# Masked memory attention, then a normalised LoRA-expert feed-forward layer, with residuals

A Trainium2 kernel in Tile, and a series of changes to it. Each change is traced through the code, then its result is given.

The kernel walks 32 pairs of 128-row tiles of `x`; each pair reads a masked memory through softmax attention, adds the result in place, is normalised, and passes through a weight matrix plus a top-2 LoRA term. `start` and `first_joint` handle the first pairs, and each later `quad(u)` finishes the products of pairs `u` and `u + 1` while it prepares attention for pairs up to `u + 4`. The weight products use Winograd-style block sums: operand sums on the Vector engine, matmuls into six `pp` PSUM banks, and Vector adds back into `xts`. The Scalar engine does statistics, exponentials and PSUM copies, the SP queue does loads and stores, and rows to be transposed cross a six-slot `ring`. `manual_schedule` keeps PE, Vector, Scalar and SP in code order, and a tile's slot is handed on when all accessors of its former owner are done.

## The inputs

The reference program's inputs, by name, type and shape:

~~~text
x: float32 [8, 1024, 1024]
ctx_2048: float32 [8, 64, 1024]
mask_BxS2_bk0: bool [8, 64]
L0_ffn_weight: float32 [1024, 1024]
L0_ffn_lora_A: float32 [8, 16, 1024]
L0_ffn_lora_B: float32 [8, 1024, 16]
L0_ffn_router_w: float32 [8, 1024]
~~~

## The kernel

This version passes the check below.

~~~python
import math
from contextlib import ExitStack
import concourse.bass as bass
import concourse.tile as tile
from concourse import mybir
from concourse.bass import ts
from concourse.masks import make_identity
from concourse._compat import with_exitstack
F32 = mybir.dt.float32
U32 = mybir.dt.uint32
U8 = mybir.dt.uint8
AF = mybir.ActivationFunctionType
ALU = mybir.AluOpType
AX = mybir.AxisListType
P = 128
EPS = 1e-5
NEG = 1e30
SCALING = 2.0
@with_exitstack
def kernel_body(
    ctx: ExitStack,
    tc: tile.TileContext,
    x: bass.AP,
    mem: bass.AP,
    mask: bass.AP,
    w_t: bass.AP,
    ar_t: bass.AP,
    lb: bass.AP,
    out: bass.AP,
):
    nc = tc.nc
    B, S, D = x.shape
    M = mem.shape[1]
    O = w_t.shape[1]
    ER = lb.shape[0]
    E = ar_t.shape[1] - ER
    R = ER // E
    KD = D // P
    HB = 512
    NH = O // HB
    NT = B * S // P
    TPB = S // P
    QD = D // 4
    NB = 32
    xf = x.rearrange("b s d -> (b s) d")
    of = out.rearrange("b s d -> (b s) d")
    memf = mem.rearrange("b m d -> (b m) d")
    NP = NT // 2
    NQ = NP // 2
    PPB = TPB // 2
    KH = KD // 2
    HK = KH // 2
    HH = HB // 2
    const = ctx.enter_context(tc.tile_pool(name="const", bufs=1))
    xpool = ctx.enter_context(tc.tile_pool(name="xpool", bufs=5))
    ring = ctx.enter_context(tc.tile_pool(name="ring", bufs=6))
    turned = ctx.enter_context(tc.tile_pool(name="turned", bufs=2))
    sums = ctx.enter_context(tc.tile_pool(name="sums", bufs=1))
    memp = ctx.enter_context(tc.tile_pool(name="memp", bufs=2))
    small = ctx.enter_context(tc.tile_pool(name="small", bufs=1))
    dram = ctx.enter_context(tc.tile_pool(name="dram", bufs=3, space=bass.MemoryType.DRAM))
    ps_at = ctx.enter_context(tc.tile_pool(name="ps_at", bufs=1, space=bass.MemoryType.PSUM))
    ps_rt = ctx.enter_context(tc.tile_pool(name="ps_rt", bufs=1, space=bass.MemoryType.PSUM))
    ps_pp = ctx.enter_context(tc.tile_pool(name="ps_pp", bufs=6, space=bass.MemoryType.PSUM))
    mm, tt = nc.tensor.matmul, nc.vector.tensor_tensor
    def bank_of(name: str):
        return ps_pp.tile([P, HB], F32, tag="pp", name=name)
    def load_blocked(dst, rows):
        v = rows.rearrange("(t i) d -> i t d", i=NB)
        for q in range(4):
            nc.sync.dma_start(
                out=dst[q * NB : (q + 1) * NB], in_=v[:, :, q * QD : (q + 1) * QD]
            )
    def transpose_blocked(dst, src):
        nc.vector.transpose(
            dst.rearrange("p k (t i) -> p t k i", i=NB),
            src.rearrange("p t (k i) -> p t k i", i=NB),
        )
    xts, xss, mems = {}, {}, {}
    def load_xs(u: int):
        xss[u] = []
        for r in range(2):
            xs = ring.tile([P, 4, QD], F32, tag="ring", name=f"xs_{u}_{r}")
            load_blocked(xs, xf[(2 * u + r) * P : (2 * u + r + 1) * P, :])
            xss[u].append(xs)
    def load_xt(u: int):
        xts[u] = xpool.tile([P, 2, D], F32, tag="xt", name=f"xt_{u}")
        v = xf[2 * u * P : (2 * u + 2) * P, :].rearrange("(j p) d -> p j d", p=P)
        for r in (0, 1) if u < 2 else (slice(0, 2),):
            nc.sync.dma_start(out=xts[u][:, r, :], in_=v[:, r, :])
    def load_mem(b: int, halves=(0, 1)):
        if b not in mems:
            mems[b] = memp.tile([2 * M, D], F32, tag="mem", name=f"mem_{b}")
        for h in halves:
            nc.sync.dma_start(out=mems[b][h * M : (h + 1) * M, :], in_=mem[b])
    art_sb = const.tile([P, KD, ER + E], F32, name="art_sb")
    art_v = ar_t.rearrange("(q k i) c -> q i k c", q=4, i=NB)
    wt_v = w_t.rearrange("(q k i) o -> q i k o", q=4, i=NB)
    blk = {}
    def load_w(kh: int, oh: int):
        w = const.tile([P, KH, HB], F32, name=f"w{kh + 1}{oh + 1}")
        for q in range(4):
            nc.sync.dma_start(
                out=w[q * NB : (q + 1) * NB, :, :],
                in_=wt_v[q][:, kh * KH : (kh + 1) * KH, ts(oh, HB)],
            )
        blk[kh + 1, oh + 1] = w
    load_xt(0)
    load_mem(0, (0,))
    mask_u8 = const.tile([P, B, M], U8, name="mask_u8")
    nc.sync.dma_start(
        out=mask_u8.rearrange("p b m -> p (b m)"),
        in_=mask.rearrange("b m -> (b m)").partition_broadcast(P),
    )
    load_mem(0, (1,))
    for q in range(4):
        nc.sync.dma_start(out=art_sb[q * NB : (q + 1) * NB, :, :], in_=art_v[q])
    load_xt(1)
    load_w(0, 0)
    load_w(1, 1)
    load_w(0, 1)
    lb_sb = const.tile([ER, O], F32, name="lb_sb")
    nc.sync.dma_start(out=lb_sb, in_=lb)
    load_w(1, 0)
    load_xs(2)
    load_xt(2)
    ident = const.tile([P, P], F32, name="ident")
    make_identity(nc, ident)
    eps_sb = const.tile([P, 2], F32, name="eps_sb")
    nc.gpsimd.memset(eps_sb[:, 0:1], EPS)
    nc.gpsimd.memset(eps_sb[:, 1:2], EPS * D)
    iota_e = const.tile([P, 2, E], F32, name="iota_e")
    for e in range(E):
        nc.gpsimd.memset(iota_e[:, :, e : e + 1], float(e))
    biases, valids = {}, {}
    def mask_bias(b: int):
        biases[b] = memp.tile([P, M], F32, tag="bias", name=f"bias_{b}")
        nc.vector.tensor_copy(biases[b], mask_u8[:, b, :])
        valids[b] = memp.tile([P, 1], F32, tag="valid", name=f"valid_{b}")
        nc.vector.tensor_reduce(valids[b], biases[b], AX.X, ALU.max)
        nc.vector.tensor_scalar(biases[b], biases[b], NEG, -NEG, ALU.mult, ALU.add)
    def keep_warm(count: int, src):
        idle = bank_of("idle")
        n = src.shape[-1]
        for _ in range(count):
            mm(idle[:, :n], ident, src, start=True, stop=True)
    def row_stats(mv, src, name: str, parts: int = P):
        st = small.tile([P, D // HB, 6], F32, tag="st", name=f"st_{name}")
        for c in range(D // HB):
            nc.vector.bn_stats(st[:parts, c, :], src[:, ts(c, HB)])
        nc.vector.bn_aggr(mv, st[:parts])
    sts, stds = {}, {}
    def x_sums(u: int):
        sm = small.tile([P, 2, 1], F32, tag="sm", name=f"sm_{u}")
        nm = small.tile([P, 2, 1], F32, tag="nm", name=f"nm_{u}")
        for r in range(2):
            nc.scalar.activation(
                nowhere, xts[u][:, r, :], AF.Identity, accum_out=sm[:, r, :]
            )
        nc.scalar.mul(nm, sm, -1.0 / D)
        stds[u] = nm
    def x_squares(u: int):
        ss = small.tile([P, 2, 1], F32, tag="ss", name=f"ss_{u}")
        for r in range(2):
            nc.scalar.activation(
                nowhere, xts[u][:, r, :], AF.Square, bias=stds[u][:, r, :],
                accum_out=ss[:, r, :],
            )
        stds[u] = ss
    def x_root(u: int):
        ss = stds[u]
        stds[u] = small.tile([P, 2, 1], F32, tag="std_att", name=f"std_att{u}")
        nc.scalar.activation(stds[u], ss, AF.Sqrt, bias=eps_sb[:, 1:2])
    def x_stats(u: int):
        x_sums(u)
        x_squares(u)
        x_root(u)
    xmv = {}
    def x_stats_vector(u: int, r: int):
        if r == 0:
            xmv[u] = small.tile([P, 2, 2], F32, tag="mv_att", name=f"mv_att{u}", bufs=2)
        row_stats(xmv[u][:, r, :], xts[u][:, r, :], f"att{u}_{r}")
    def x_std(u: int):
        mv = xmv.pop(u)
        stds[u] = small.tile([P, 2, 1], F32, tag="std_att", name=f"std_att{u}")
        nc.scalar.activation(
            stds[u], mv[:, :, 1:2], AF.Sqrt, bias=eps_sb[:, 1:2], scale=float(D)
        )
    junk = const.tile([P, D], mybir.dt.bfloat16, name="junk")
    nowhere = junk
    fts = {}
    def f_sums(u: int):
        sm = small.tile([P, 2, 1], F32, tag="smf", name=f"smf_{u}")
        nm = small.tile([P, 2, 1], F32, tag="nmf", name=f"nmf_{u}")
        for r in range(2):
            nc.scalar.activation(
                nowhere, xts[u][:, r, :], AF.Identity, accum_out=sm[:, r, :]
            )
        nc.scalar.mul(nm, sm, -1.0 / D)
        fts[u] = nm
    def f_squares(u: int):
        nm = fts[u]
        ss = small.tile([P, 2, 1], F32, tag="ssf", name=f"ssf_{u}")
        for r in range(2):
            nc.scalar.activation(
                nowhere, xts[u][:, r, :], AF.Square, bias=nm[:, r, :], accum_out=ss[:, r, :]
            )
        fts[u] = nm, ss
    def f_std(u: int):
        nm, ss = fts[u]
        std = small.tile([P, 2, 1], F32, tag="stdf", name=f"stdf_{u}")
        nc.scalar.activation(std, ss, AF.Sqrt, bias=eps_sb[:, 0:1], scale=1.0 / D)
        fts[u] = nm, std
    def f_rows(u: int):
        nm, std = fts.pop(u)
        rstd = small.tile([P, 2, 1], F32, tag="rstdf", name=f"rstdf_{u}")
        nc.vector.reciprocal(rstd, std)
        nmr = small.tile([P, 2, 1], F32, tag="nmrf", name=f"nmrf_{u}")
        tt(nmr, nm, rstd, ALU.mult)
        for r in range(2):
            h = ring.tile([P, D], F32, tag="ring", name=f"h_{u}_{r}")
            hss.setdefault(u, []).append(h)
            nc.scalar.activation(
                h, xts[u][:, r, :], AF.Identity, bias=nmr[:, r, :], scale=rstd[:, r, :]
            )
        norm_send(u)
    def blocked(src):
        return src.rearrange("p (q k i) -> p k q i", q=4, i=NB)
    mcs, mem_ts = {}, {}
    def centre_mem(b: int, chunks: bool):
        m = mems[b]
        if (b, "mv") not in mcs:
            mv = small.tile([P, 2], F32, tag="mv_mem", name=f"mv_mem_{b}", bufs=2)
            row_stats(mv[:M], m[:M], f"mem_{b}", M)
            mcs[b, "mv"] = mv
        mc = ring.tile([P, D], F32, tag="ring", name=f"memc_{b}_{chunks}")
        nc.vector.tensor_scalar(
            mc[:M].rearrange("p (k q i) -> p k q i", q=4, i=NB) if chunks else mc[:M],
            blocked(m[:M]) if chunks else m[:M],
            mcs[b, "mv"][:M, 0:1],
            None,
            ALU.subtract,
        )
        return mc
    def void_mem(b: int):
        nc.scalar.activation(mems[b], mems[b], AF.Identity, scale=valids[b])
    def turn_mem_pe(b: int, chunks: bool):
        mc = centre_mem(b, chunks)
        mt = memp.tile([P, KD, M], F32, tag="memT", name=f"memT_{b}_{chunks}", bufs=1)
        tr = ps_at.tile([P, KD, M], F32, tag="at", name=f"trm_{b}_{chunks}")
        for k in range(KD):
            nc.tensor.transpose(tr[:, k, :], mc[:M, ts(k, P)], ident[:M, :M])
        nc.scalar.copy(mt, tr)
        mem_ts[b, chunks] = mt
    def send_mem(b: int):
        mc = centre_mem(b, False)
        mcs[b] = dram.tile([M, D], F32, tag="md", name=f"md_{b}", bufs=2)
        nc.sync.dma_start(out=mcs[b], in_=mc[:M])
        void_mem(b)
        msr = ring.tile([P, D], F32, tag="ring", name=f"ms_{b}")
        ms = msr[:, : M // NB * QD].rearrange("p (t c) -> p t c", c=QD)
        load_blocked(ms, mcs[b])
        mcs[b, "ms"] = ms
    def turn_mem(b: int):
        mt = memp.tile([P, KD, M], F32, tag="memT", name=f"memT_{b}_True", bufs=1)
        transpose_blocked(mt, mcs[b, "ms"])
        mem_ts[b, True] = mt
    x_ts, scs, ps, pts, ros, hds, hss = {}, {}, {}, {}, {}, {}, {}
    def transpose_pe(parts, src, name: str):
        for c in range(2):
            v = bank_of(f"tr_{name}_{c}").rearrange("p (k i) -> p k i", i=P)
            for k in range(KH):
                nc.tensor.transpose(v[:, k, :], src[:, ts(c * KH + k, P)], ident)
            nc.scalar.copy(parts[c], v)
    def xT_tile(u: int, r: int):
        t = ring.tile([P, KD, P], F32, tag="ring", name=f"xT_{u}_{r}")
        x_ts.setdefault(u, []).append(t)
        return t
    def att_turn_pe(u: int, r: int):
        t = xT_tile(u, r)
        transpose_pe((t[:, :KH, :], t[:, KH:, :]), xts[u][:, r, :], f"x{u}_{r}")
    def att_turn(u: int):
        for r in range(2):
            transpose_blocked(xT_tile(u, r), xss[u][r])
    def att_scores(u: int):
        mt = mem_ts[u // PPB, u > 1]
        sct = ps_at.tile([2 * M, P], F32, tag="at", name=f"sct_{u}")
        for k in range(KD):
            for r in range(2):
                mm(
                    sct[r * M : (r + 1) * M, :], mt[:, k, :], x_ts[u][r][:, k, :],
                    start=(k == 0), stop=(k == KD - 1),
                )
        scs[u] = small.tile([2 * M, P], F32, tag="tp", name=f"scts_{u}", bufs=2)
        nc.scalar.copy(scs[u], sct)
    def att_rstd(u: int):
        sts[u] = small.tile([P, 2, 1], F32, tag="rstd_att", name=f"rstd_att{u}")
        nc.vector.reciprocal(sts[u], stds.pop(u))
    def att_sc(u: int):
        sc = ps_at.tile([P, 2, M], F32, tag="at", name=f"sc_{u}")
        nc.tensor.transpose(sc.rearrange("p j m -> p (j m)"), scs.pop(u), ident)
        scs[u] = sc
    def att_exp(u: int):
        b, rstd, sc = u // PPB, sts.pop(u), scs.pop(u)
        s = small.tile([P, 2, M], F32, tag="s", name=f"s_{u}")
        for r in range(2):
            nc.vector.scalar_tensor_tensor(
                s[:, r, :], sc[:, r, :], rstd[:, r, :], biases[b], ALU.mult, ALU.add
            )
        mx = small.tile([P, 2], F32, tag="mx", name=f"mx_{u}")
        nc.vector.tensor_reduce(mx, s, AX.X, ALU.max, negate=True)
        den = small.tile([P, 2], F32, tag="den", name=f"den_{u}")
        for r in range(2):
            nc.scalar.activation(
                s[:, r, :], s[:, r, :], AF.Exp, bias=mx[:, r : r + 1],
                accum_out=den[:, r : r + 1],
            )
        ps[u] = s, den
    def att_divide(u: int):
        s, den = ps[u]
        rden = small.tile([P, 2], F32, tag="rden", name=f"rden_{u}")
        nc.vector.reciprocal(rden, den)
        tt(s, s, rden.unsqueeze(2).to_broadcast([P, 2, M]), ALU.mult)
        ps[u] = s
    def att_turn_p(u: int):
        ptp = ps_at.tile([2 * M, P], F32, tag="at", name=f"ptp_{u}")
        nc.tensor.transpose(ptp, ps.pop(u).rearrange("p j m -> p (j m)"), ident)
        pts[u] = small.tile([2 * M, P], F32, tag="tp", name=f"pt_{u}", bufs=2)
        nc.scalar.copy(pts[u], ptp)
    def att_readout(u: int):
        m = mems[u // PPB]
        for c in range(NH):
            for r in range(2):
                ro = bank_of(f"ro_{u}_{c}_{r}")
                rows = slice(r * M, (r + 1) * M)
                mm(ro, pts[u][rows, :], m[rows, ts(c, HB)], start=True, stop=True)
                ros[u, c, r] = ro
    def att_add_tile(u: int, r: int):
        for c in range(NH):
            add(u, ros.pop((u, c, r)), r, c)
    def att_add(u: int):
        for r in range(2):
            att_add_tile(u, r)
    nst = {}
    def norm_stats(u: int, r: int, at_once: bool = True):
        mv = small.tile([P, 2], F32, tag=f"mv_ffn{r}", name=f"mv_ffn{u}_{r}")
        row_stats(mv, xts[u][:, r, :], f"ffn{u}_{r}")
        nst[u, r] = mv
        if at_once:
            norm_std(u, r)
    def norm_std(u: int, r: int):
        mv = nst[u, r]
        std = small.tile([P, 1], F32, tag=f"std_ffn{r}", name=f"std_ffn{u}_{r}")
        nc.scalar.activation(std, mv[:, 1:2], AF.Sqrt, bias=eps_sb[:, 0:1])
        nst[u, r] = mv, std
    def norm_rows(u: int, r: int, here: bool):
        mv, std = nst.pop((u, r))
        rstd = small.tile([P, 1], F32, tag=f"rstd_ffn{r}", name=f"rstd_ffn{u}_{r}")
        nc.vector.reciprocal(rstd, std)
        h = ring.tile([P, D], F32, tag="ring", name=f"h_{u}_{r}")
        hss.setdefault(u, []).append(h)
        if here:
            nc.vector.tensor_scalar(
                h.rearrange("p (k q i) -> p k q i", q=4, i=NB), blocked(xts[u][:, r, :]),
                mv[:, 0:1], rstd, ALU.subtract, ALU.mult,
            )
            return
        nmr = small.tile([P, 1], F32, tag=f"nmr{r}", name=f"nmr{u}_{r}")
        nc.vector.scalar_tensor_tensor(nmr, mv[:, 0:1], -1.0, rstd, ALU.mult, ALU.mult)
        nc.scalar.activation(h, xts[u][:, r, :], AF.Identity, bias=nmr, scale=rstd)
    def norm_send(u: int):
        hds[u] = dram.tile([2 * P, D], F32, tag="hd", name=f"hd_{u}")
        hs_in, hss[u] = hss[u], []
        for r in range(2):
            nc.sync.dma_start(out=hds[u][r * P : (r + 1) * P, :], in_=hs_in[r])
        for r in range(2):
            hs = ring.tile([P, 4, QD], F32, tag="ring", name=f"hs_{u}_{r}")
            load_blocked(hs, hds[u][r * P : (r + 1) * P, :])
            hss[u].append(hs)
    has, hbs, pas, axls, axwts, sms = {}, {}, {}, {}, {}, {}
    def h_tiles(u: int):
        has[u] = turned.tile([P, 2, KH, P], F32, tag="hA", name=f"hA_{u}")
        hbs[u] = turned.tile([P, 2, KH, P], F32, tag="hB", name=f"hB_{u}", bufs=3)
    def rt_turn_pe(u: int, r: int):
        if r == 0:
            h_tiles(u)
        transpose_pe((has[u][:, r], hbs[u][:, r]), hss[u][r], f"h{u}_{r}")
    def rt_turn_tile(u: int, r: int):
        if r == 0:
            h_tiles(u)
        half = KH * NB
        for t, c in ((has[u], 0), (hbs[u], half)):
            transpose_blocked(t[:, r], hss[u][r][:, :, c : c + half])
    def rt_turn(u: int):
        for r in range(2):
            rt_turn_tile(u, r)
    def rt_low_rank(u: int):
        for r in range(2):
            rt_low_rank_tile(u, r)
    def rt_low_rank_tile(u: int, r: int):
        if r == 0:
            pas[u] = ps_rt.tile([P, 2, ER + E], F32, tag="rt", name=f"pa_{u}")
        pa = pas[u]
        for k in range(KD):
            h = (has[u] if k < KH else hbs[u])[:, r, k % KH, :]
            mm(pa[:, r, :], h, art_sb[:, k, :], start=(k == 0), stop=(k == KD - 1))
        if r == 1:
            axls[u] = small.tile([P, 2, ER + E], F32, tag="axl", name=f"axl_{u}", bufs=1)
            nc.scalar.copy(axls[u], pas.pop(u))
    def rt_top(u: int):
        axl = axls[u]
        top = small.tile([P, 2, 8], F32, tag="top", name=f"top_{u}")
        idx = small.tile([P, 2, 8], U32, tag="idx", name=f"idx_{u}")
        for r in range(2):
            nc.vector.max(top[:, r, :], axl[:, r, ER : ER + E])
        dl = small.tile([P, 2, 1], F32, tag="dl", name=f"dl_{u}")
        tt(dl, top[:, :, 1:2], top[:, :, 0:1], ALU.subtract)
        e2 = small.tile([P, 2, 1], F32, tag="e2", name=f"e2_{u}")
        nc.scalar.activation(e2, dl, AF.Exp)
        for r in range(2):
            nc.vector.max_index(idx[:, r, :], top[:, r, :], axl[:, r, ER : ER + E])
        idf = small.tile([P, 2, 2], F32, tag="idf", name=f"idf_{u}")
        nc.vector.tensor_copy(idf, idx[:, :, 0:2])
        we = small.tile([P, 2, E], F32, tag="we", name=f"we_{u}")
        we2 = small.tile([P, 2, E], F32, tag="we2", name=f"we2_{u}")
        for t, i in ((we, 0), (we2, 1)):
            tt(t, iota_e, idf[:, :, i : i + 1].to_broadcast([P, 2, E]), ALU.is_equal)
        w1 = small.tile([P, 2, 1], F32, tag="w1", name=f"w1_{u}")
        nc.vector.tensor_scalar(w1, e2, 1.0, None, ALU.add)
        nc.vector.reciprocal(w1, w1)
        w2 = small.tile([P, 2, 1], F32, tag="w2", name=f"w2_{u}")
        tt(w2, w1, e2, ALU.mult)
        for t, w in ((we, w1), (we2, w2)):
            tt(t, t, w.to_broadcast([P, 2, E]), ALU.mult)
        tt(we, we, we2, ALU.add)
        for r in range(2):
            ax_e = axl[:, r, :ER].rearrange("p (e r) -> p e r", r=R)
            tt(ax_e, ax_e, we[:, r, :].unsqueeze(2).to_broadcast([P, E, R]), ALU.mult)
    def rt_turn_low_rank(u: int):
        axl = axls.pop(u)
        trw = ps_rt.tile([ER, 2, P], F32, tag="rt", name=f"trw_{u}")
        for r in range(2):
            nc.tensor.transpose(trw[:, r, :], axl[:, r, :ER], ident)
        axwts[u] = small.tile([ER, 2, P], F32, tag="axwt", name=f"axwt_{u}", bufs=2)
        nc.scalar.copy(axwts[u], trw)
    def block_sums(outs, a11, a12, a21, a22):
        s1, s2, s3, s4 = outs
        def one():
            tt(s1, a21, a22, ALU.add)
            tt(s2, s1, a11, ALU.subtract)
        def two():
            tt(s4, a12, s2, ALU.subtract)
            tt(s3, a11, a21, ALU.subtract)
        return one, two
    def rt_sums(u: int):
        sms[u] = sums.tile([P, 2, KH, P], F32, tag="s14", name=f"s14_{u}", bufs=2)
        s2, s3 = [
            sums.tile([P, 2, HK, P], F32, tag=f"s{i}", name=f"s{i}_{u}").rearrange(
                "p h k i -> p (h k) i"
            )
            for i in (2, 3)
        ]
        outs = sss[u] = sms[u][:, 0], s2, s3, sms[u][:, 1]
        ha, hb = has[u], hbs[u]
        for do in block_sums(outs, ha[:, 0], hb[:, 0], ha[:, 1], hb[:, 1]):
            do()
    sss = {}
    w11, w21, w22, w12 = blk[1, 1], blk[2, 1], blk[2, 2], blk[1, 2]
    t2, t3, t4 = [const.tile([P, KH, HB], F32, name=f"t{i}") for i in (2, 3, 4)]
    t1 = w12
    def weight_sums(*todo):
        for k in range(KH):
            for o, x1, x2, op in todo:
                tt(o[:, k, :], x1[:, k, :], x2[:, k, :], op)
    quarters = {}
    def quarter(w, i: int, j: int):
        return w[:, i * HK : (i + 1) * HK, j * HH : (j + 1) * HH]
    def quarter_sums(name: str, w):
        b11, b12, b21, b22 = [quarter(w, i, j) for i in (0, 1) for j in (0, 1)]
        q2, q3, q4 = [
            const.tile([P, HK, HH], F32, name=f"{name}_{i}") for i in (2, 3, 4)
        ]
        tt(q3, b22, b12, ALU.subtract)
        tt(q2, q3, b11, ALU.add)
        tt(b12, b12, b11, ALU.subtract)
        tt(q4, b21, q2, ALU.subtract)
        quarters[name] = b11, b21, b22, b12, q2, q3, q4
    def add(u: int, bank, r: int, c: int):
        xc = xts[u][:, r, ts(c, HB)]
        tt(xc, bank, xc, ALU.add)
    def lora(u: int, bank, r: int, c0: int, n: int):
        mm(bank, axwts[u][:, r, :], lb_sb[:, c0 : c0 + n], start=False, stop=True,
           skip_group_check=True)
    def block(bank, a, w, start: bool, between=None, after: int = 0):
        n = a.shape[1]
        if between and not isinstance(between, dict):
            between = {after: between}
        for k in range(n):
            mm(bank, a[:, k, :], w[:, k, :], start=(start and k == 0), stop=(k == n - 1),
               skip_group_check=True)
            if between and k in between:
                between[k]()
    pps = {}
    def product(u: int, i: int, between=None, after: int = 0):
        if i == 1:
            pps[u] = bank_of(f"b5_{u}") if u < 2 else None, bank_of(f"ch_{u}")
        b5, chain = pps[u]
        if i == 1:
            block(chain, has[u][:, 0], w11, True, between, after)
        elif i == 5:
            block(b5, sms[u][:, 0], t1, True, between, after)
        elif i == 6:
            block(chain, sss[u][1], t2, False, between, after)
        elif i == 7:
            block(chain, sss[u][2], t3, False, between, after)
        else:
            lora(u, chain, 1, HB, HB)
    def product_add(u: int, i: int):
        b5, chain = pps[u]
        if i == 5:
            add(u, b5, 1, 1)
            add(u, b5, 0, 1)
        else:
            add(u, chain, *{1: (0, 0), 6: (0, 1), 7: (1, 0), 8: (1, 1)}[i])
    L2 = {2: (0, 0), 3: (0, 1), 4: (1, 0), 5: (None, 1)}
    def joint_plain(i: int, p: int, between=None, after: int = 0):
        r, c = L2[i]
        bank = bank_of(f"j{i}_{p}")
        a, w = {
            2: (hbs[p][:, 0], w21), 3: (sms[p][:, 1], w22), 4: (hbs[p][:, 1], t4)
        }[i]
        block(bank, a, w, True, between, after)
        lora(p, bank, r, c * HB, HB)
        return lambda: add(p, bank, r, c)
    jss = {}
    def joint_sums(i: int, u: int):
        tags = "s2", "s3", "q3", "q4"
        outs = [
            sums.tile([P, 2, HK, P], F32, tag=t, name=f"{t}_j{i}_{u}") for t in tags
        ]
        of_pair = sms if i == 5 else hbs
        up, lo = of_pair[u], of_pair[u + 1]
        for r, j in ((0, 5), (1, 3)) if i == 5 else ((0, 2), (1, 4)):
            jss[j] = [o[:, r] for o in outs]
        return block_sums(
            outs, up[:, :, :HK], up[:, :, HK:], lo[:, :, :HK], lo[:, :, HK:]
        )
    def joint(i: int, u: int, hooks):
        v = u + 1
        r, c = L2[i]
        a, d = [
            {2: hbs[p][:, 0], 3: sms[p][:, 1], 4: hbs[p][:, 1], 5: sms[p][:, 0]}[i]
            for p in (u, v)
        ]
        s1, s2, s3, s4 = jss.pop(i)
        name = {2: "w21", 3: "w22", 4: "t4", 5: "t1"}[i]
        b11, b21, b22, q1, q2, q3, q4 = quarters[name]
        lower, upper = bank_of(f"jl{i}_{u}"), bank_of(f"ju{i}_{u}")
        p2, p5, p4, chain = [b[:, k * HH : (k + 1) * HH] for b in (upper, lower) for k in (0, 1)]
        def to_x(p, src, first: int, n: int):
            cols = slice(c * HB + first, c * HB + first + n)
            if r is None:
                xc = xts[p][:, :, cols]
                src = src.unsqueeze(1).to_broadcast([P, 2, n])
            else:
                xc = xts[p][:, r, cols]
            tt(xc, src, xc, ALU.add)
        def part(p, k: int, src):
            to_x(p, src, k * HH, HH)
        def low(p, bank, k: int):
            if r is not None:
                lora(p, bank, r, c * HB + k * HH, HH)
        def hook(step: int):
            for do in hooks.get(step, ()):
                do()
        block(p4, d[:, HK:], q4, True)
        low(v, p4, 0)
        hook(1)
        block(chain, a[:, :HK], b11, True)
        part(u, 0, chain)
        hook(2)
        block(p2, a[:, HK:], b21, True)
        low(u, p2, 0)
        hook(3)
        block(p5, s1, q1, True)
        part(v, 1, p5)
        hook(4)
        block(chain, s2, q2, False)
        part(u, 1, chain)
        hook(5)
        block(p5, s4, b22, False)
        low(u, p5, 1)
        hook(6)
        block(chain, s3, q3, False)
        part(v, 0, chain)
        to_x(u, upper, 0, HB)
        hook(7)
        def end():
            low(v, chain, 1)
            to_x(v, lower, 0, HB)
        return end
    def store(u: int, r: int, cols=slice(0, D)):
        nc.sync.dma_start(
            out=of[(2 * u + r) * P : (2 * u + r + 1) * P, cols], in_=xts[u][:, r, cols]
        )
    def start():
        keep_warm(8, ident)
        for r in range(2):
            x_stats_vector(0, r)
            att_turn_pe(0, r)
        keep_warm(5, ident)
        turn_mem_pe(0, False)
        mask_bias(0)
        x_std(0)
        void_mem(0)
        keep_warm(2, ident)
        att_rstd(0)
        att_scores(0)
        att_sc(0)
        att_exp(0)
        x_stats_vector(1, 0)
        att_turn_pe(1, 0)
        att_divide(0)
        att_turn_p(0)
        att_readout(0)
        x_stats_vector(1, 1)
        x_std(1)
        att_turn_pe(1, 1)
        att_add_tile(0, 0)
        norm_stats(0, 0)
        att_add_tile(0, 1)
        norm_rows(0, 0, True)
        norm_stats(0, 1)
        att_scores(1)
        keep_warm(2, w11[:, 0, :])
        rt_turn_pe(0, 0)
        norm_rows(0, 1, True)
        att_rstd(1)
        att_sc(1)
        att_exp(1)
        product(0, 1)
        rt_turn_pe(0, 1)
        att_divide(1)
        att_turn_p(1)
        rt_low_rank(0)
        nc.scalar.mul(lb_sb, lb_sb, SCALING)
        product_add(0, 1)
        rt_sums(0)
        att_readout(1)
        weight_sums((t3, w22, w12, ALU.subtract), (t2, t3, w11, ALU.add))
        product(0, 6)
        rt_top(0)
        product_add(0, 6)
        rt_turn_low_rank(0)
        weight_sums((t1, w12, w11, ALU.subtract))
        product(0, 7)
        att_add_tile(1, 0)
        product_add(0, 7)
        norm_stats(1, 0)
        att_add_tile(1, 1)
        norm_rows(1, 0, True)
        norm_stats(1, 1)
        product(0, 5)
        product(0, 8)
        product_add(0, 5)
        norm_rows(1, 1, True)
        rt_turn_pe(1, 0)
        turn_mem_pe(0, True)
        product(1, 1)
        product_add(0, 8)
        rt_turn_pe(1, 1)
        x_stats(2)
        att_turn(2)
        product_add(1, 1)
        rt_low_rank(1)
        rt_sums(1)
        att_scores(2)
        load_xs(3)
        load_xt(3)
        load_mem(1)
        product(1, 6, lambda: att_sc(2))
        att_rstd(2)
        att_exp(2)
        att_turn(3)
        rt_top(1)
        product_add(1, 6)
        att_divide(2)
        product(1, 5, lambda: att_turn_p(2), 2)
        rt_turn_low_rank(1)
        weight_sums((t4, w21, t2, ALU.subtract))
        product_add(1, 5)
        product(1, 7)
        product_add(1, 7)
        att_readout(2)
        product(1, 8)
        att_add(2)
        product_add(1, 8)
    def norm(u: int):
        for r in range(2):
            norm_rows(u, r, False)
        norm_send(u)
    def first_joint():
        end = joint_plain(3, 0)
        x_stats(3)
        for r in range(2):
            norm_stats(2, r)
        norm(2)
        end()
        att_scores(3)
        end = joint_plain(3, 1, lambda: att_sc(3))
        att_rstd(3)
        att_exp(3)
        end()
        att_divide(3)
        load_xs(4)
        load_xt(4)
        end = joint_plain(2, 0, lambda: att_turn_p(3), 1)
        mask_bias(1)
        send_mem(1)
        end()
        att_readout(3)
        end = joint_plain(2, 1)
        att_add(3)
        rt_turn(2)
        end()
        for r in range(2):
            norm_stats(3, r)
        norm(3)
        store(0, 0)
        store(1, 0)
        x_stats(4)
        quarter_sums("w22", w22)
        end = joint_plain(4, 0)
        turn_mem(1)
        att_turn(4)
        load_xs(5)
        end()
        att_scores(4)
        rt_sums(2)
        end = joint_plain(4, 1, lambda: att_sc(4), 1)
        att_rstd(4)
        att_exp(4)
        quarter_sums("t1", t1)
        att_divide(4)
        def last():
            end()
            for p in (0, 1):
                store(p, 1)
            att_turn_p(4)
        pending.append(last)
    pending = []
    def quad(u: int):
        v, n, m, f = [u + i for i in range(1, 5)]
        more = n < NP
        far = f < NP
        b = f // PPB
        new_mem = far and f % PPB == 0
        product(u, 1)
        pending.pop()()
        product_add(u, 1)
        if more:
            load_xt(m)
        if new_mem:
            load_mem(b)
        rt_low_rank_tile(u, 0)
        rt_turn(v)
        product(u, 6)
        if more:
            att_turn(m)
        product_add(u, 6)
        if far:
            load_xs(f)
            load_xt(f)
        rt_low_rank_tile(u, 1)
        product(u, 7)
        rt_top(u)
        if more:
            x_sums(m)
            x_squares(m)
        product_add(u, 7)
        if more:
            att_readout(n)
            att_scores(m)
            rt_turn_low_rank(u)
            att_add(n)
        rt_sums(v)
        if u == 2:
            quarter_sums("w21", w21)
        if more:
            product(v, 1, {0: lambda: att_sc(m), 2: lambda: product(u, 8)})
            x_root(m)
            att_rstd(m)
            att_exp(m)
            product_add(u, 8)
            product_add(v, 1)
            if new_mem:
                mask_bias(b)
                send_mem(b)
            f_sums(n)
            att_divide(m)
            rt_low_rank_tile(v, 0)
            product(v, 6, lambda: att_turn_p(m), 1)
            f_squares(n)
            f_std(n)
        else:
            product(v, 1, {0: lambda: rt_turn_low_rank(u), 2: lambda: product(u, 8)})
            product_add(u, 8)
            product_add(v, 1)
            rt_low_rank_tile(v, 0)
            product(v, 6)
        if far:
            att_turn(f)
        product_add(v, 6)
        rt_low_rank_tile(v, 1)
        product(v, 7)
        rt_top(v)
        if more:
            f_rows(n)
        if new_mem:
            turn_mem(b)
        product_add(v, 7)
        one, two = joint_sums(5, u)
        one()
        if more:
            att_readout(m)
        if far:
            att_scores(f)
        if u == 2:
            quarter_sums("t4", t4)
        if more:
            rt_turn_low_rank(v)
            att_add(m)
        two()
        def low_v():
            product(v, 8)
            product_add(v, 8)
        if more:
            hooks = {2: [low_v]}
        else:
            hooks = {1: [lambda: rt_turn_low_rank(v)], 3: [low_v]}
        if far:
            x_sums(f)
            x_squares(f)
            x_root(f)
            hooks[3] = [lambda: att_sc(f)]
        end_5 = joint(5, u, hooks)
        hooks = {1: [end_5]}
        if more:
            f_sums(m)
            hooks[5] = [lambda: rt_turn(n)]
        if far:
            hooks[2] = [lambda: att_rstd(f), lambda: att_exp(f)]
        end_3 = joint(3, u, hooks)
        one, two = joint_sums(2, u)
        one()
        hooks = {1: [end_3], 2: [two]}
        if more:
            f_squares(m)
            f_std(m)
            hooks[5] = [lambda: f_rows(m)]
        if far:
            hooks[3] = [lambda: att_divide(f), lambda: att_turn_p(f)]
        end_2 = joint(2, u, hooks)
        def rows_0():
            end_2()
            for p in (u, v):
                store(p, 0)
            if m + 2 < NP:
                load_xs(m + 2)
        hooks = {1: [rows_0]}
        if more:
            hooks[5] = [lambda: rt_sums(n)]
        end_4 = joint(4, u, hooks)
        def last():
            end_4()
            for p in (u, v):
                store(p, 1)
        pending.append(last)
    engines = mybir.EngineType
    with tc.manual_schedule(engines={engines.PE, engines.DVE, engines.Activation, engines.SP}):
        start()
        first_joint()
        for q in range(1, NQ):
            quad(2 * q)
        pending.pop()()
_OUT_SHAPE = (8, 1024, 1024)
def kernel(**inputs):
    import numpy as _np
    import concourse.bacc as _bacc
    import concourse.tile as _tile
    from concourse import mybir as _mybir
    from concourse.bass_utils import run_bass_kernel_spmd as _run
    lora_a = _np.asarray(inputs["L0_ffn_lora_A"])
    lora_b = _np.asarray(inputs["L0_ffn_lora_B"])
    n_e, n_r, d_in = lora_a.shape
    router = _np.asarray(inputs["L0_ffn_router_w"])
    laid_out = {
        "x": _np.asarray(inputs["x"]),
        "ctx": _np.asarray(inputs["ctx_2048"]),
        "mask": _np.asarray(inputs["mask_BxS2_bk0"]),
        "w_t": _np.asarray(inputs["L0_ffn_weight"]).T,
        "ar_t": _np.concatenate([lora_a.reshape(n_e * n_r, d_in), router], axis=0).T,
        "lb": lora_b.transpose(0, 2, 1).reshape(n_e * n_r, lora_b.shape[1]),
    }
    nc = _bacc.Bacc("TRN2", target_bir_lowering=False, num_devices=1)
    arrays, args = {}, []
    for name, a in laid_out.items():
        a = _np.ascontiguousarray(a)
        arrays[f"in_{name}_dram"] = a
        args.append(
            nc.dram_tensor(
                f"in_{name}_dram", a.shape, _mybir.dt.from_np(a.dtype), kind="ExternalInput"
            ).ap()
        )
    args.append(
        nc.dram_tensor("out_0_dram", _OUT_SHAPE, _mybir.dt.float32, kind="ExternalOutput").ap()
    )
    with _tile.TileContext(nc) as tc:
        kernel_body(tc, *args)
    r = _run(nc, [arrays], core_ids=[0])
    return r.results[0]["out_0_dram"]
~~~

## The check

Each version is built for the chip and then run in the instruction-level simulator with its race detector on. The run must end, and the outputs must be finite and agree with the reference within bounds. A version can fail by a data race (a PSUM bank conflict among them), a semaphore race, a deadlock, NaN or inf, wrong values, a read of memory that it has not written, or a refusal by the build. The simulator fills memory that was never written with NaN and refuses most reads of bytes that still belong to an earlier tile. Tile gives a tile its slot at its first write; tiles of one tag take their slots in the order in which the code first writes them, while other ready work may be reordered; a deadlock over slots is found when the kernel is built.

## Change 1, to the kernel above

~~~diff
--- before.py
+++ after.py
@@ -178,7 +178,7 @@
     xmv = {}
     def x_stats_vector(u: int, r: int):
         if r == 0:
-            xmv[u] = small.tile([P, 2, 2], F32, tag="mv_att", name=f"mv_att{u}", bufs=2)
+            xmv[u] = small.tile([P, 2, 2], F32, tag="mv_att", name=f"mv_att{u}")
         row_stats(xmv[u][:, r, :], xts[u][:, r, :], f"att{u}_{r}")
     def x_std(u: int):
         mv = xmv.pop(u)
@@ -230,7 +230,7 @@
     def centre_mem(b: int, chunks: bool):
         m = mems[b]
         if (b, "mv") not in mcs:
-            mv = small.tile([P, 2], F32, tag="mv_mem", name=f"mv_mem_{b}", bufs=2)
+            mv = small.tile([P, 2], F32, tag="mv_mem", name=f"mv_mem_{b}")
             row_stats(mv[:M], m[:M], f"mem_{b}", M)
             mcs[b, "mv"] = mv
         mc = ring.tile([P, D], F32, tag="ring", name=f"memc_{b}_{chunks}")
@@ -784,22 +784,22 @@
             rt_turn_low_rank(u)
             att_add(n)
         rt_sums(v)
+        if new_mem:
+            mask_bias(b)
+            send_mem(b)
         if u == 2:
             quarter_sums("w21", w21)
         if more:
-            product(v, 1, {0: lambda: att_sc(m), 2: lambda: product(u, 8)})
+            product(v, 1, {1: lambda: product(u, 8), 2: lambda: att_sc(m)})
+            product_add(u, 8)
+            product_add(v, 1)
+            rt_low_rank_tile(v, 0)
             x_root(m)
             att_rstd(m)
+            f_sums(n)
             att_exp(m)
-            product_add(u, 8)
-            product_add(v, 1)
-            if new_mem:
-                mask_bias(b)
-                send_mem(b)
-            f_sums(n)
             att_divide(m)
-            rt_low_rank_tile(v, 0)
-            product(v, 6, lambda: att_turn_p(m), 1)
+            product(v, 6, lambda: att_turn_p(m), 2)
             f_squares(n)
             f_std(n)
         else:
@@ -824,6 +824,7 @@
         if more:
             att_readout(m)
         if far:
+            x_sums(f)
             att_scores(f)
         if u == 2:
             quarter_sums("t4", t4)
@@ -835,31 +836,30 @@
             product(v, 8)
             product_add(v, 8)
         if more:
-            hooks = {2: [low_v]}
+            hooks = {1: [low_v]}
         else:
             hooks = {1: [lambda: rt_turn_low_rank(v)], 3: [low_v]}
         if far:
-            x_sums(f)
             x_squares(f)
             x_root(f)
             hooks[3] = [lambda: att_sc(f)]
+            hooks[5] = [lambda: att_rstd(f), lambda: att_exp(f)]
         end_5 = joint(5, u, hooks)
         hooks = {1: [end_5]}
         if more:
             f_sums(m)
+            f_squares(m)
+            f_std(m)
             hooks[5] = [lambda: rt_turn(n)]
         if far:
-            hooks[2] = [lambda: att_rstd(f), lambda: att_exp(f)]
+            hooks[1].append(lambda: att_divide(f))
+            hooks[3] = [lambda: att_turn_p(f)]
         end_3 = joint(3, u, hooks)
         one, two = joint_sums(2, u)
         one()
         hooks = {1: [end_3], 2: [two]}
         if more:
-            f_squares(m)
-            f_std(m)
             hooks[5] = [lambda: f_rows(m)]
-        if far:
-            hooks[3] = [lambda: att_divide(f), lambda: att_turn_p(f)]
         end_2 = joint(2, u, hooks)
         def rows_0():
             end_2()
~~~

The change leaves `mv_att` and `mv_mem` one slot each and, in `quad`, moves `send_mem(b)`, `product(u, 8)`, the attention steps of `m` and `f`, and the row statistics. Two things are to be checked: whether each `mv_att` and `mv_mem` tile has had its last read before the next is written, and whether the single `at` slot is free for each `sct`, `sc` and `ptp` in the new order.

`x_stats_vector` is called only in `start`, for pairs 0 and 1; `x_stats`, or its three parts called singly in `quad`, serves later pairs from `sm`, `nm` and `ss`. The last read of `mv_att0` is the Sqrt in `x_std(0)`, which stands before `x_stats_vector(1, 0)` and needs nothing of pair 1, so one slot passes on. `mv_mem_0` is read by the subtractions of both `turn_mem_pe(0, ...)` calls, ahead of `send_mem(1)`. Each `send_mem(b)` writes its own tile and reads it in the next `tensor_scalar`, all in Vector order. Between its old place in `quad` and its new one no `ring` tile is written and nothing goes to SP, so its move leaves the `ring` and SP orders as they were; there the two `xT_m`, the two `xs_f`, `memc` and `ms` make six.

In `quad` the `at` slot goes to `sct`, `sc` and `ptp` of `m`, then of `f`. The copy in `att_scores(m)` empties `sct` before `att_sc(m)` at step 2 of `product(v, 1, ...)`. `att_exp(m)` reads `sc`, and `att_divide(m)` finishes the weights, before `att_turn_p(m)` in `product(v, 6, ...)`.

The copy to `pt` precedes `att_scores(f)`. Hooks 3 and 5 of `joint(5, ...)` write and read `sc_f`; hooks 1 and 3 of `joint(3, ...)` divide and transpose. Every release waits only on earlier code.

Verdict: it passes the check.

Result: the version passed the check.

## Change 2, on top of change 1

~~~diff
--- before.py
+++ after.py
@@ -178,7 +178,7 @@
     xmv = {}
     def x_stats_vector(u: int, r: int):
         if r == 0:
-            xmv[u] = small.tile([P, 2, 2], F32, tag="mv_att", name=f"mv_att{u}")
+            xmv[u] = small.tile([P, 2, 2], F32, tag="mv_att", name=f"mv_att{u}", bufs=2)
         row_stats(xmv[u][:, r, :], xts[u][:, r, :], f"att{u}_{r}")
     def x_std(u: int):
         mv = xmv.pop(u)
@@ -230,7 +230,7 @@
     def centre_mem(b: int, chunks: bool):
         m = mems[b]
         if (b, "mv") not in mcs:
-            mv = small.tile([P, 2], F32, tag="mv_mem", name=f"mv_mem_{b}")
+            mv = small.tile([P, 2], F32, tag="mv_mem", name=f"mv_mem_{b}", bufs=2)
             row_stats(mv[:M], m[:M], f"mem_{b}", M)
             mcs[b, "mv"] = mv
         mc = ring.tile([P, D], F32, tag="ring", name=f"memc_{b}_{chunks}")
@@ -503,7 +503,7 @@
     pps = {}
     def product(u: int, i: int, between=None, after: int = 0):
         if i == 1:
-            pps[u] = bank_of(f"b5_{u}") if u < 2 else None, bank_of(f"ch_{u}")
+            pps[u] = bank_of(f"b5_{u}"), bank_of(f"ch_{u}")
         b5, chain = pps[u]
         if i == 1:
             block(chain, has[u][:, 0], w11, True, between, after)
~~~

The change restores two slots for `mv_att` and `mv_mem`, and makes `product` call `bank_of` for `b5` at every `u` instead of only for `u < 2`. Two things are to be checked: whether the `b5` tiles of `u >= 2` leave enough of the six `pp` banks for the tiles written after them, and whether every `b5` that `product_add` reads was written by `product(u, 5)`.

`bank_of` only declares a tile, and a slot is given at the first write. The one write to `b5` is `block(b5, sms[u][:, 0], t1, True, between, after)`, under `i == 5`. `quad` calls `product` with 1, 6, 7 and 8 only, so for `u >= 2` the `b5` tile is never written and takes none of the six banks.

The written tiles fit. `ch_u` and the four `ro` banks of `att_readout(n)` make five, and `ch_v` in `product(v, 1, ...)` makes six. `att_add(n)` and `product_add(u, 8)` then return five. `att_readout(m)` brings the count back to five, `jl5` is the sixth, and `ju5` takes a bank returned by `att_add(m)`, which stands ahead of the joint in Vector order.

`product_add` reads `b5` only for `i == 5`. Those calls, `product_add(0, 5)` and `product_add(1, 5)`, stand in `start`, each after the `product` call with 5 of its own pair. There `block` starts at `k == 0` over all 512 columns, so every value read was written.

Verdict: it passes the check.

Result: the version passed the check.

## Change 3, to the kernel above

~~~diff
--- before.py
+++ after.py
@@ -826,7 +826,7 @@
         if far:
             att_scores(f)
         if u == 2:
-            quarter_sums("t4", t4)
+            quarter_sums("w21", w21)
         if more:
             rt_turn_low_rank(v)
             att_add(m)
@@ -850,7 +850,10 @@
             hooks[5] = [lambda: rt_turn(n)]
         if far:
             hooks[2] = [lambda: att_rstd(f), lambda: att_exp(f)]
+            hooks[7] = [lambda: att_divide(f)]
         end_3 = joint(3, u, hooks)
+        if m + 2 < NP:
+            load_xs(m + 2)
         one, two = joint_sums(2, u)
         one()
         hooks = {1: [end_3], 2: [two]}
@@ -859,14 +862,16 @@
             f_std(m)
             hooks[5] = [lambda: f_rows(m)]
         if far:
-            hooks[3] = [lambda: att_divide(f), lambda: att_turn_p(f)]
+            hooks[3] = [lambda: att_turn_p(f)]
+        if u == 2:
+            hooks[7] = [lambda: quarter_sums("t4", t4)]
         end_2 = joint(2, u, hooks)
         def rows_0():
             end_2()
             for p in (u, v):
                 store(p, 0)
             if m + 2 < NP:
-                load_xs(m + 2)
+                load_xt(m + 2)
         hooks = {1: [rows_0]}
         if more:
             hooks[5] = [lambda: rt_sums(n)]
~~~

The change puts `quarter_sums("w21", w21)` where `t4`'s call stood, moves `t4`'s call and `att_divide(f)` into hooks, issues `load_xs(m + 2)` earlier and calls `load_xt(m + 2)` in `rows_0`. Two things are to be checked: whether `joint(2, ...)` uses quarters formed from the original `w21`, and whether `xpool` can free a slot for `load_xt(m + 2)` at its place in the SP order.

At `u == 2` the call `quarter_sums("w21", w21)` after `rt_sums(v)` is still there, and the edited line makes a second one. Each call runs `tt(b12, b12, b11, ALU.subtract)` in place. The second therefore starts from `b12 - b11`, leaves `b12 - 2*b11`, and builds its `q3`, `q2` and `q4` from the changed block. `joint(2, ...)` would multiply by wrong quarters, a fault that only a run could show.

`xpool` has five slots. When `quad(2)` starts, pairs 0 to 4 own them. `pending.pop()()` stores the last rows of pairs 0 and 1, and `load_xt(m)` and `load_xt(f)` give those slots to pairs 5 and 6. Now pairs 2 to 6 fill the pool.

`rows_0`, in hook 1 of `joint(4, ...)`, then puts `load_xt(7)` on SP. Pairs 2 and 3 keep their slots until `store(p, 1)` in `last`, which `quad(4)` issues on the same SP queue, behind that load. Pairs 4 to 6 are stored later still. The load waits for a store that waits behind it: a deadlock, found at the build before any value is computed.

Verdict: it deadlocks.

Result: the version deadlocked.

~~~text
DeadlockException: Deadlock detected!
Tile xt_7_1546 (needed by I-1547, InstDMACopy from kernel.py::90) is waiting for a slot of tag 'xt' of pool 'xpool' (bufs=5); all of that tag's slots are held by xt_2_135, xt_3_659, xt_4_859, xt_5_1065, xt_6_1101.
If the tiles on a line above must be live at the same time, raise bufs= for their tag or give some of them another tag.
  line 923, in kernel: with _tile.TileContext(nc) as tc:
~~~

## Change 4, on top of change 2

~~~diff
--- before.py
+++ after.py
@@ -728,6 +728,7 @@
         norm(3)
         store(0, 0)
         store(1, 0)
+        load_xs(5)
         x_stats(4)
         quarter_sums("w22", w22)
         end = joint_plain(4, 0)
~~~

The change adds a `load_xs(5)` call before `x_stats(4)` in `first_joint` and keeps the existing call after `att_turn(4)`. Two things are to be checked: whether `ring` can give slots to the added `xs_5` tiles and then to `xT_4` while `hs_3`, `xs_4` and `ms_1` are held, and whether `att_turn(5)` reads an `xs_5` pair that is fully loaded and still holds its slots.

`load_xs` resets `xss[u] = []`, so the second call drops the first `xs_5` pair from the list, and no instruction reads it. Its only accessors are its own loads, and each tile is released once its four DMAs have landed. At the added call `hs_3` and `xs_4` hold four of the six slots and `ms_1` a fifth. The sixth can serve the two added tiles in turn. `turn_mem(1)` reads and frees `ms_1`, and it needs neither `xs_5` nor `xT_4`. Beside the four, two slots therefore come free for `xT_4`. `att_turn(4)` writes them and reads `xs_4`, which releases those two for the second `xs_5` pair: two `hs_3`, two `xT_4`, two `xs_5`, six in all.

In `quad(2)`, `m` is 5, and `att_turn(m)` takes `xss[5][r]`, the second pair. `load_blocked` fills each tile with four DMAs, one per 32-partition group, covering all 128 partitions and four blocks of 256 columns. The transpose waits for all four. It is itself an accessor, so the pair's slots are not released until it has read them.

Verdict: it passes the check.

Result: the version passed the check.
